# A change to a kernel

A Trainium2 kernel in raw Bass. Each change is traced through the code before it is run; then its result is given, and at the end why.

## The inputs

From the reference program:

~~~python
kernel_name = 'mk_gnn_resnorm_d4_gnn_r8_4827f5'
~~~

The reference program's inputs, by name, type and shape:

~~~text
x: float32 [1250, 768]
src: int32 [20000]
dst: int32 [20000]
edge_type_34: int32 [20000]
edge_weight1: float32 [20000, 1]
L0_gnn_W_ah: float32 [768, 768]
L0_gnn_b_ah: float32 [768]
L0_gnn_W0: float32 [768, 768]
L0_gnn_a_src0: float32 [4, 192]
L0_gnn_a_dst0: float32 [4, 192]
L0_gnn_b0: float32 [768]
L0_gnn_W1: float32 [768, 768]
L0_gnn_a_src1: float32 [4, 192]
L0_gnn_a_dst1: float32 [4, 192]
L0_gnn_b1: float32 [768]
L0_gnn_W2: float32 [768, 768]
L0_gnn_a_src2: float32 [4, 192]
L0_gnn_a_dst2: float32 [4, 192]
L0_gnn_b2: float32 [768]
L0_gnn_W_out: float32 [2304, 768]
L0_gnn_b_out: float32 [768]
L1_gnn_W: float32 [768, 768]
L1_gnn_b: float32 [768]
L2_gnn_W: float32 [64, 64]
L2_gnn_attn_l: float32 [1, 12, 64]
L2_gnn_attn_r: float32 [1, 12, 64]
L2_gnn_W_res: float32 [64, 64]
L3_gnn_W_rel: float32 [34, 768, 768]
L3_gnn_W_root: float32 [768, 768]
L3_gnn_b_rgcn: float32 [768]
L3_gnn_W_gcn: float32 [768, 768]
L3_gnn_b_gcn: float32 [768]
~~~

## The kernel

This version passes the check below. Parts that the changes do not touch are left out, as marked.

~~~python
from contextlib import ExitStack, contextmanager
import concourse.bass as bass
from concourse import mybir
F32 = mybir.dt.float32
F32R = mybir.dt.float32r
BF16 = mybir.dt.bfloat16
I32 = mybir.dt.int32
U16 = mybir.dt.uint16
ALU = mybir.AluOpType
ACT = mybir.ActivationFunctionType
AX = mybir.AxisListType.X
P = 128
N = 1250
NT = (N + P - 1) // P
# ... lines 15 to 27 left out
NONE = -1.0e30
# ... lines 29 to 33 left out
class Steps:
    def __init__(self, eng, sem, carrier=None):
        self.eng, self.sem, self.base, self.k, self.carrier = eng, sem, 0, 0, carrier
    def __call__(self, ins):
        ins.then_inc(self.sem, 1)
        self.k += 1
        self.eng.wait_ge(self.sem, self.base + self.k)
# ... lines 41 to 43 left out
    def wait(self):
        self.eng.wait_ge(self.sem, self.base + self.k)
    def carry(self):
        self.eng.sem_inc(self.carrier, 1)
    @contextmanager
    def loop(self, times, per):
        start = self.base + self.k
        with self.eng.Fori(0, times) as i:
# ... lines 52 to 55 left out
def build(nc, a, out):
    ctx = ExitStack()
    with ctx:
        def sb(name, shape, dt=F32):
            return ctx.enter_context(nc.sbuf_tensor(name, shape, dt))
        def sem(name):
            return ctx.enter_context(nc.semaphore(name))
# ... lines 63 to 80 left out
        ident = sb("ident", [P, P])
# ... lines 82 to 91 left out
        lr = sb("lr", [P, 240])
        invs = sb("invs", [P, RT])
        with nc.sbuf_tensor("mask1", [P, NT * NP], BF16) as mask1, nc.sbuf_tensor("work", [P, WORK], F32) as work, \
# ... lines 95 to 103 left out
        ps = ctx.enter_context(nc.psum_tensor("ps", [P, 8, 512], F32))
        psf = ps[:, :, :].rearrange("p b n -> p (b n)")
# ... lines 106 to 119 left out
        def tile_rows(j):
            return N - j * P if isinstance(j, int) and j == NT - 1 else P
# ... lines 122 to 125 left out
        def meet(eng):
            meetings[eng] = meetings.get(eng, 0) + 1
            eng.drain().then_inc(met, 1)
            eng.wait_ge(met, 5 * meetings[eng])
# ... lines 130 to 134 left out
        class Dense:
            def __init__(self, name, rows, weights, w_at, rows_at, xt_at, bias=None, bias_at=None, beside=None, split=None, single=False, pieces=1, resident=False):
# ... lines 137 to 139 left out
                self.rows, self.w, self.K = rows, weights, len(rows)
# ... lines 141 to 158 left out
            def load(self, sp, parts=None):
                for r in range(self.K) if parts is None else parts:
                    sp.dma_start(self.w_at[r] if isinstance(self.w_at, list) else self.w_at[:, r * KC:(r + 1) * KC, :],
                                 self.w[r].rearrange("(c p) n -> p c n", p=P)).then_inc(self.w_in, 16)
                if self.bias is not None and (parts is None or 1 in parts):
                    sp.dma_start(self.bias_at, self.bias.rearrange("(a n) -> a n", a=1)).then_inc(self.w_in, 16)
            def load_piece(self, sp, c):
                sp.dma_start(self.w_at[:, c, :], self.w[0][c * P:(c + 1) * P, :]).then_inc(self.w_in, 16)
            def stream_tile(self, sp, j, u, rows=None):
                n = rows or tile_rows(j)
                sp.wait_ge(self.turned, self.b["turned"] + self.K * (j + 1))
                for r in range(self.K):
                    sp.dma_start(self.rows_at[0:n, u, r, :], self.rows[r][bass.ds(j * P, n), :]).then_inc(self.rows_in[u], 16)
# ... lines 172 to 184 left out
            def multiply(self, pe):
# ... lines 186 to 191 left out
                def turn(i, u, r):
# ... lines 193 to 197 left out
                    for c in range(KC):
                        last = pe.transpose(ps[:, 2 * (q % 2) + c // 3, (c % 3) * P:(c % 3 + 1) * P],
                                            self.rows_at[:, u, r, c * P:(c + 1) * P], ident[:, :])
# ... lines 201 to 224 left out
                if K == 1:
                    turn(0, 0, 0)
                    turn(0, 1, 0)
                    with pe.Fori(0, NT // 2 - 1) as i:
                        for u in range(2):
                            times(i, u)
                            turn(i + 1, u, 0)
                    for u in range(2):
                        times(NT // 2 - 1, u)
                else:
                    with pe.Fori(0, NT // 2) as i:
                        for u in range(2):
                            for r in range(K):
                                turn(i, u, r)
                            times(i, u)
            def multiply_resident(self, pe, rows, ready):
# ... lines 241 to 245 left out
                def turn(j):
# ... lines 247 to 249 left out
                    for c in range(KC):
                        last = pe.transpose(ps[:, 2 * (j % 2) + c // 3, (c % 3) * P:(c % 3 + 1) * P], rows(j)[:, c * P:(c + 1) * P], ident[:, :])
# ... lines 252 to 260 left out
                turn(0)
                for j in range(NT):
                    if j + 1 < NT:
                        turn(j + 1)
                    times(j)
            def multiply_single(self, pe, between):
# ... lines 267 to 270 left out
                def turn(j):
                    pe.wait_ge(self.rows_in[j % 2], self.b["rows_in"] + 16 * (j // 2 + 1))
                    for c in range(KC):
                        last = pe.transpose(ps[:, c // 3, (c % 3) * P:(c % 3 + 1) * P], self.rows_at[:, j % 2, 0, c * P:(c + 1) * P],
                                            ident[:, :])
# ... lines 276 to 286 left out
                turn(0)
                pe.wait_ge(self.w_in, self.b[self.pick] + 16 * (1 + (self.bias is not None)))
                for j in range(NT):
                    pe.wait_ge(self.taken, self.b["taken"] + j + 1)
                    if j + 1 < NT:
                        turn(j + 1)
                    times(j)
                    between(j)
            def take(self, act, i, u, col=None, step=None):
                K, j = self.K, 2 * i + u
                act.wait_ge(self.product, self.b["product"] + j + 1)
                for r in range(K):
# ... lines 299 to 310 left out
                    elif self.split is not None:
# ... lines 312 to 405 left out
        lr0 = [[lr[:, (2 * l + k) * 4 * NT:(2 * l + k + 1) * 4 * NT].rearrange("p (h j) -> p h j", h=4) for k in range(2)] for l in range(3)]
        lr2 = [lr[:, k * 12 * NT:(k + 1) * 12 * NT].rearrange("p (h j) -> p h j", h=12) for k in range(2)]
        s_vecs, s_hready, s_hread = sem("attention_vectors_in"), sem("h_tile_ready"), sem("h_tile_read")
        def sp_phase1(sp):
# ... lines 410 to 412 left out
            W_AH.load(sp)
# ... lines 414 to 416 left out
            W_H[0].load(sp)
# ... lines 418 to 424 left out
            for l in range(3):
                if l:
                    sp.wait_ge(W_AH.product, (W_AH if l == 1 else W_H[0]).all_products)
                    W_H[l].load(sp)
# ... lines 429 to 577 left out
        def pool_phase1(g, step):
            step(g.memset(ones[:, :], 1.0))
            g.sem_inc(s_const, 1)
            step(g.memset(ident[:, :], 0.0))
            step(g.affine_select(out=ident[:, :], in_=ident[:, :], compare_op=ALU.not_equal, fill=1.0,
# ... lines 583 to 619 left out
        counted = [psf[:, b * 512:b * 512 + CW] for b in (4, 0)]
# ... lines 621 to 626 left out
        def dve_compare(v, k, u):
# ... lines 628 to 630 left out
            v.tensor_tensor(oh_t[:, slots, :], iota[:, 0:P].unsqueeze(1).to_broadcast([P, GT, P]),
                            dr[:, :, 1].unsqueeze(2).to_broadcast([P, GT, P]), ALU.is_equal)
            v.tensor_tensor(oh_s[:, slots, NP:CW], iota[:, 0:R].unsqueeze(1).to_broadcast([P, GT, R]),
                            dr[:, :, 2].unsqueeze(2).to_broadcast([P, GT, R]), ALU.is_equal)
# ... lines 635 to 637 left out
        def dve_add(v, step, k, u=0):
# ... lines 639 to 657 left out
        turned_ps = [psf[:, 3 * 512 + u * NP:3 * 512 + (u + 1) * NP] for u in range(2)]
# ... lines 659 to 676 left out
        def dve_mask(v, step, j):
            row = crow[:, j % 2, :]
            v.wait_ge(s_row, j + 1)
            dg = row[:, j * P:(j + 1) * P]
            step(v.tensor_tensor(dg, dg, ident[:, :], ALU.add))
            v.sem_inc(s_crow, 1)
            step(v.tensor_scalar(mask1[:, j * NP:(j + 1) * NP], row, 0.0, NONE, ALU.is_equal, ALU.mult))
            v.sem_inc(s_rused, 1)
        def dve_mask2(v, step, j):
            c = ct[:, j * CW:j * CW + NP]
            step.count(v.tensor_scalar(c.bitcast(BF16), c, 0.0, NONE, ALU.is_equal, ALU.mult))
        def pe_phase3(pe):
# ... lines 689 to 691 left out
            with pe.Fori(0, NT // 2) as i:
                for u in range(2):
# ... lines 694 to 696 left out
                    for k, s in enumerate((0, 1, 2, 3, 4, 5, 6, 7, 8, 9) if u == 0 else (2, 3, 4, 5, 6, 7, 8, 9, 0, 1)):
                        if k == 8:
                            pe.wait_ge(s_cout, j + 2)
                        last = pe.transpose(turned_ps[u][:, s * P:(s + 1) * P], crow[:, u, s * P:(s + 1) * P], ident[:, :])
                    last.then_inc(s_cturn, 1)
            pe.wait_ge(s_cout, 2 + NT)
        def act_phase3(act):
            def row(j, u):
                act.wait_ge(s_cturn, j + 1)
                act.wait_ge(s_rused, j + 1)
                act.activation(crow[:, u, :], ct[:, bass.ds(j * CW, NP)], ACT.Copy).then_inc(s_row, 1)
            def turned(j, u):
                act.wait_ge(s_cturn, j + 3)
                act.activation(cnt3[:, :, bass.ds(j * P, P)], turned_ps[u].rearrange("p (s n) -> p s n", n=P), ACT.Copy)\
                   .then_inc(s_cout, 1)
            act.sem_inc(s_cout, 2)
            act_lr_rows(act, 1, att0.lrt)
            act.wait_ge(s_cta, 2 + BG)
            row(0, 0)
            act.wait_ge(s_deg, 1)
            act.activation(dinv[:, :], deg, ACT.Sqrt).then_inc(s_root, 1)
            with act.Fori(0, NT // 2 - 1) as i:
                for u in range(2):
                    row(2 * i + u + 1, 1 - u)
                    turned(2 * i + u, u)
            row(NT - 1, 1)
            turned(NT - 2, 0)
            turned(NT - 1, 1)
        def pe_lr_rows(pe, n):
            for k in range(2):
                last = pe.transpose(ps[0:12 * NT, 7, k * P:(k + 1) * P], lr[:, k * 12 * NT:(k + 1) * 12 * NT], ident[:, :])
            last.then_inc(att_sems[0][0], 1)
        def act_lr_rows(act, n, lrt):
            act.wait_ge(att_sems[0][0], n)
            act.activation(lrt[0:12 * NT, :], ps[0:12 * NT, 7, 0:2 * P], ACT.Copy).then_inc(att_sems[0][1], 1)
        def sp_lr_rows(sp, n, lrt):
            sp.wait_ge(att_sems[0][1], n)
            sp.dma_start(lrow_d.rearrange("(k p) n -> p k n", k=2), lrt[0:12 * NT, :].rearrange("p (k n) -> p k n", k=2))\
              .then_inc(att_sems[0][2], 16)
            sp.wait_ge(att_sems[0][2], 16 * n)
        att_sems = ([sem(f"att_{n}") for n in ("columns_turned", "columns_copied", "rows_stored")],
                    *([sem(f"att_{n}{u}") for u in range(k)] for n, k in (("l_row_in", 2), ("r_row_in", 2), ("shift_row_in", 2),
                                                                         ("features_in", 3), ("head_stored", 2))),
# ... lines 740 to 745 stand in the diff
            AHEAD = 4
            def __init__(self, turn, C, mask, columns, outs, isolated):
                self.turn = turn
                self.C, self.mask, self.columns, self.outs, self.isolated = C, mask, columns, outs, isolated
                self.narrow = C < P
                self.banks = 2 if self.narrow else 5
                self.b0 = 6 if self.narrow else 3
                self.tpb = NT // self.banks
                cv = Carve(work, WORK)
                if self.narrow:
                    cv(NT * D)
                self.Lb = [cv(N) for _ in range(2)]
                self.Rb = [cv(N)]
                self.lrt = cv(2 * P)
                self.Rb.append(cv(N))
                self.p = [cv(NP) for _ in range(3)]
                self.junk = cv(N)
                self.o = [cv(NT * C) for _ in range(2)]
                if self.narrow:
                    self.flat = cv(NP)[0:C + 1, :]
                    self.feat = lambda h, s: ft[:, s, h * (C + 1):(h + 1) * (C + 1)]
                else:
                    h5 = Carve(hbuf, NT * (D + 12))
                    self.slots = [h5(NT * (C + 1)).rearrange("p (j c) -> p j c", j=NT) for _ in range(3)]
                    self.feat = lambda h, s: self.slots[h % 3][:, s, :]
                self.l2, self.r4 = cv(24 * NT), cv(24 * NT)
                self.mh = [cv(NT) for _ in range(2)]
                self.y, self.z, self.M, self.c, self.den = (cv(NT) for _ in range(5))
                self.d = cv(NT)
                self.ones3 = cv(P, BF16, 3)
                self.ident = cv(P, BF16)
                self.turned = cv(P, BF16, 3 * NT)
                self.parts = [cv(3 * NT, BF16) for _ in range(2)]
                self.crow = [cv(NP, BF16, 3) for _ in range(2)]
                self.used = cv.at
                H, T = self.H, NT * self.H
                self.at = {"l_row": 8 * H, "r_row": 8 * H, "shift_row": 8 * H, "stored": 8 * H, "cols": 1, "max": T, "c": H, "c_out": 16 * H,
                           "relu": 3 * T, "add": 3 * T, "exp": 3 * T, "p": T, "agg": T, "free": 5 * H, "out": H}
                if not self.narrow:
                    self.at = {n: 0 for n in self.at}
                (self.rows, self.s_L, self.s_R, self.s_c_in, self.s_feat, self.s_stored, self.s_cols, self.s_max, self.s_c, self.s_c_out,
                 self.s_relu, self.s_add, self.s_exp, self.s_p, self.s_agg, self.s_free, self.s_out, self.s_flat, self.s_back,
                 self.s_primed) = att_sems
            def row(self, v):
                return lrow_d[v:v + NT, :].rearrange("j p -> (j p)")[0:N].partition_broadcast(P)
            def sp(self, sp, before=lambda: None):
                H = self.H
                def l_row(h):
                    if h >= 2:
                        sp.wait_ge(self.s_max, self.at["max"] + NT * (h - 1))
                    sp.dma_start(self.Lb[h % 2], self.row(self.columns[h][0])).then_inc(self.s_L[h % 2], 16)
                def r_row(h):
                    if h >= 2:
                        sp.wait_ge(self.s_relu, self.at["relu"] + 3 * NT * (h - 1))
                    sp.dma_start(self.Rb[h % 2], self.row(self.columns[h][1])).then_inc(self.s_R[h % 2], 16)
                def features(h, j0=0, j1=NT):
                    sp.dma_start(self.slots[h % 3][:, j0:j1, :],
                                 h_d[h // 4].rearrange("(j p) n -> p j n", p=P)[:, j0:j1, (h % 4) * 193:(h % 4 + 1) * 193])\
                      .then_inc(self.s_feat[h % 3], 16)
                def unit_done(q):
                    sp.wait_ge(self.s_agg, self.at["agg"] + (3 if self.narrow else 1) * (q + 1))
                def first_shift():
                    sp.wait_ge(first_turned[1], self.turn)
                    sp.dma_start(shift_d[0].rearrange("t (j p) -> (t j) p", p=P), self.turned).then_inc(self.s_c_out, 16)
                    sp.wait_ge(self.s_c_out, self.at["c_out"] + 16)
                    sp.dma_start(self.crow[0], shift_d[0]).then_inc(self.s_c_in[0], 16)
                def parts(h):
                    if not self.narrow:
                        return
                    if h:
                        sp.wait_ge(s_cols6, h)
                    for k, dram in enumerate((res_d, x2_d)):
                        sp.dma_start(parts6[:, k], dram.rearrange("(j p) n -> p j n", p=P)[:, :, h * 64:(h + 1) * 64]).then_inc(s_parts6, 16)
                def shift(h):
                    sp.wait_ge(self.s_c, self.at["c"] + h + 1)
                    sp.dma_start(shift_d[h].rearrange("t (j p) -> p t j", p=P), self.parts[h % 2].rearrange("p (t j) -> p t j", t=3),
                                 allow_slow_non_contiguous=True).then_inc(self.s_c_out, 16)
                    sp.wait_ge(self.s_c_out, self.at["c_out"] + 16 * (h + 1))
# ... lines 824 to 830 stand in the diff
                if not self.narrow:
                    for h in range(2):
                        for j in range(0, NT, 2):
                            features(h, j, j + 2)
                first_shift()
                l_row(2)
                shift(1)
                for h in range(H):
                    if h + 1 < H:
                        r_row(h + 1)
                    unit_done(NT * h + 1)
                    if h + 3 < H:
                        l_row(h + 3)
                    if h + 2 < H and not self.narrow:
                        for k in range(5):
                            unit_done(NT * h + 2 + k)
                            features(h + 2, 2 * k, 2 * k + 2)
                    parts(h)
                    if h + 2 < H:
                        shift(h + 2)
            def pool_rows(self, g, step):
                for h in range(self.H - 1):
                    g.wait_ge(self.s_out, self.at["out"] + h + 1)
                    self.columns_of_rows(g, step, h)
            def columns_of_rows(self, eng, step, h):
# ... lines 856 to 863 stand in the diff
                for h in range(self.H):
                    beside(h)
                    g.wait_ge(self.s_out, self.at["out"] + h + 1)
                    dram, h0 = self.outs[h]
                    g.dma_start(dram.rearrange("(j p) n -> p j n", p=P)[:, :, h0 * C:(h0 + 1) * C],
                                self.o[h % 2].rearrange("p (j c) -> p j c", j=NT)).then_inc(self.s_stored[h % 2], 16)
                for u in range(2):
                    g.wait_ge(self.s_stored[u], self.at["stored"] + 16 * (self.H // 2))
            def dve(self, v, step, before=lambda j: None):
                H, C = self.H, self.C
                def maximum(t):
# ... lines 875 to 886 stand in the diff
                def shifts(h):
                    m, r0 = self.mh[h % 2], self.columns[h][1]
                    v.wait_ge(self.s_max, self.at["max"] + NT * (h + 1))
                    if self.isolated:
                        step(v.tensor_scalar(self.y, m, 0.1 * NONE, -NONE, ALU.is_lt, ALU.mult))
                        step(v.tensor_tensor(m, m, self.y, ALU.add))
                    step(v.tensor_tensor(self.z, m, lr[:, r0:r0 + NT], ALU.add))
                    step(v.scalar_tensor_tensor(self.M, self.z, SLOPE, self.z, ALU.mult, ALU.max))
                    step(v.scalar_tensor_tensor(self.c, self.M, -1.25, self.r4[:, r0:r0 + NT], ALU.mult, ALU.add))
                    if h >= 2:
                        v.wait_ge(self.s_c_out, self.at["c_out"] + 16 * (h - 1))
                    b = [self.parts[h % 2][:, k * NT:(k + 1) * NT] for k in range(3)]
                    step(v.tensor_copy(b[0], self.c))
                    step(v.tensor_tensor(self.d, self.c, b[0], ALU.subtract))
                    step(v.tensor_copy(b[1], self.d))
                    v.tensor_tensor(b[2], self.d, b[1], ALU.subtract).then_inc(self.s_c, 1)
                def weigh(q):
                    p = self.p[q % 3]
                    v.wait_ge(self.s_exp, self.at["exp"] + 3 * (q + 1))
                    v.scalar_tensor_tensor(p[:, 0:N], p[:, 0:N], 1.0, cnt3[:, q % NT, 0:N], ALU.min, ALU.mult).then_inc(self.s_p, 1)
                def evict(h):
                    if self.narrow:
                        v.wait_ge(self.s_back, h + 1)
                    else:
                        v.wait_ge(self.s_agg, self.at["agg"] + NT * (h + 1))
                    if h >= 2 and self.narrow:
                        v.wait_ge(s_cols6, h - 1)
                    elif h >= 2:
                        v.wait_ge(self.s_stored[h % 2], self.at["stored"] + 16 * (h // 2))
                    acc = ps[:, self.b0:self.b0 + self.banks, 0:self.tpb * (C + 1)].rearrange("p b (t c) -> p b t c", c=C + 1)
                    den = self.den.rearrange("p (b t) -> p b t", b=self.banks)
                    o = self.o[h % 2].rearrange("p (b t c) -> p b t c", b=self.banks, c=C)
                    step(v.tensor_scalar(den, acc[:, :, :, C], TINY, None, ALU.max if self.narrow else ALU.add))
                    step(v.reciprocal(self.den, self.den))
                    for b in range(self.banks):
                        ins = v.tensor_tensor(o[:, b], acc[:, b, :, 0:C], den[:, b].unsqueeze(2).to_broadcast([P, self.tpb, C]), ALU.mult)
                        ins.then_inc(self.s_free, 1)
                    v.wait_ge(self.s_free, self.at["free"] + self.banks * (h + 1))
                    v.sem_inc(self.s_out, 1)
                step.count(v.tensor_scalar(self.l2, lr[:, 0:24 * NT], SLOPE, None, ALU.mult))
                step.count(v.tensor_scalar(self.r4, lr[:, 0:24 * NT], 0.25, None, ALU.mult))
                for p in self.p:
                    step.count(v.memset(p[:, N:NP], 0.0))
                step.count(v.tensor_copy(self.ident, ident[:, :]))
# ... lines 931 to 937 left out
                late = 3 if self.narrow else 0
                for q in range(NT * H):
# ... lines 940 to 946 left out
                    if self.narrow and q >= 2 * NT and q % (2 * NT) == late + 4:
                        stats6(v, step, q // NT - 1)
                evict(H - 1)
                if self.narrow:
# ... lines 951 to 953 left out
            def pe(self, pe):
                H, C = self.H, self.C
                def add(q):
# ... lines 957 to 959 left out
                    def piece(b, c0, c1):
# ... lines 961 to 963 left out
                        pe.matmul(ps[:, b, 0:c1 - c0], self.ones3, self.crow[h % 2][:, c0:c1], start=False, stop=True,
                                  skip_group_check=True).then_inc(self.s_add, 1)
                    return [lambda b=b, c0=c0, c1=c1: piece(b, c0, c1) for b, (c0, c1) in enumerate(self.CUTS)]
                def turn_back(h):
                    pe.wait_ge(self.s_flat, 3 * (h + 1))
                    if h:
                        pe.wait_ge(self.s_free, self.at["free"] + self.banks * h)
                    for dt in range(NT):
                        b, t = divmod(dt, self.tpb)
                        last = pe.transpose(ps[:, self.b0 + b, t * (C + 1):(t + 1) * (C + 1)], self.flat[:, dt * P:(dt + 1) * P],
                                            ident[0:C + 1, 0:C + 1])
                    last.then_inc(self.s_back, 1)
                def total(q):
                    h, s = divmod(q, NT)
                    adds = add(q + 2)
                    p = self.p[q % 3]
                    if s == 0 and not self.narrow:
                        pe.wait_ge(self.s_feat[h % 3], 16 * 5 * (h // 3 + 1))
                    pe.wait_ge(self.s_p, self.at["p"] + q + 1)
                    if self.narrow:
                        for k, n0 in enumerate(range(0, NP, 512)):
                            n1 = min(NP, n0 + 512)
                            if s == 0 and h:
                                pe.wait_ge(self.s_flat, 3 * (h - 1) + k + 1)
                            last = pe.matmul(ps[0:C + 1, 3 + k, 0:n1 - n0], self.feat(h, s), p[:, n0:n1], start=(s == 0), stop=(s == NT - 1))
                            last.then_inc(self.s_agg, 1)
                            adds[k]()
                        if s == 1 and h:
                            turn_back(h - 1)
                        return
                    for dt in range(NT):
                        b, t = divmod(dt, self.tpb)
                        if s == 0 and t == 0 and h:
                            pe.wait_ge(self.s_free, self.at["free"] + self.banks * (h - 1) + b + 1)
                        last = pe.matmul(ps[:, self.b0 + b, t * (C + 1):(t + 1) * (C + 1)], p[:, dt * P:(dt + 1) * P], self.feat(h, s),
                                         start=(s == 0 and t == 0), stop=(s == NT - 1), skip_group_check=True)
                        if dt == NT - 1:
                            last.then_inc(self.s_agg, 1)
                        if dt in (1, 4, 7):
                            adds[dt // 3]()
                pe.wait_ge(self.s_c, self.at["c"] + 1)
                pe.transpose(ps[0:3 * NT, 7, 448:512].bitcast(BF16), self.parts[0], self.ident).then_inc(first_turned[0], 1)
                for q in range(2):
                    for piece in add(q):
                        piece()
                for q in range(NT * H):
# ... lines 1010 to 1015 stand in the diff
                      .then_inc(self.s_primed, 1)
            def act(self, act):
                H = self.H
                def relu(q, b):
                    if q >= NT * H:
                        return
                    h, s = divmod(q, NT)
                    c0, c1 = self.CUTS[b]
                    if s == 0 and b == 0:
                        act.wait_ge(self.s_R[h % 2], self.at["r_row"] + 16 * (h // 2 + 1))
                    col = self.columns[h][0] + s
                    if q:
                        act.wait_ge(self.s_exp, self.at["exp"] + 3 * (q - 1) + b + 1)
                    act.activation(ps[:, b, 0:c1 - c0], self.Rb[h % 2][:, c0:c1], ACT.Relu, bias=lr[:, col:col + 1]).then_inc(self.s_relu, 1)
                def exponent(q, b):
                    h, s = divmod(q, NT)
                    c0, c1 = self.CUTS[b]
                    col = self.columns[h][0] + s
                    if b == 0 and q >= 3:
                        act.wait_ge(self.s_agg, self.at["agg"] + (3 if self.narrow else 1) * (q - 2))
                    act.wait_ge(self.s_add, self.at["add"] + 3 * q + b + 1)
                    act.activation(self.p[q % 3][:, c0:c1], ps[:, b, 0:c1 - c0], ACT.Exp, bias=self.l2[:, col:col + 1], scale=1.0 - SLOPE)\
                       .then_inc(self.s_exp, 1)
                def sums_out(h, k):
                    if k == 0 and h:
                        act.wait_ge(self.s_back, h)
                    act.wait_ge(self.s_agg, self.at["agg"] + 3 * (NT * (h + 1) - 1) + k + 1)
                    n0, n1 = 512 * k, min(NP, 512 * (k + 1))
                    act.activation(self.flat[:, n0:n1], ps[0:self.C + 1, 3 + k, 0:n1 - n0], ACT.Copy).then_inc(self.s_flat, 1)
                act.wait_ge(self.s_primed, 6 if self.narrow else 3)
                act.wait_ge(self.s_cols, self.at["cols"] + 1)
                for b in range(3):
                    relu(0, b)
                act.wait_ge(first_turned[0], self.turn)
                act.activation(self.turned, ps[0:3 * NT, 7, 448:512].bitcast(BF16), ACT.Copy).then_inc(first_turned[1], 1)
                for q in range(NT * H):
                    turn = self.narrow and q >= NT and q % NT == 1
                    exponent(q, 0)
                    if turn:
# ... lines 1055 to 1057 left out
                    if turn:
                        sums_out(q // NT - 1, 1)
                    exponent(q, 2)
                    if turn:
# ... lines 1062 to 1064 left out
                if self.narrow:
# ... lines 1066 to 1075 left out
        def store_tiles(g, step, ready, slots, dst, stored, before=0):
# ... lines 1077 to 1108 left out
        def sp_wout(sp):
# ... lines 1110 to 1129 left out
            conv1.dense.load(sp)
# ... lines 1131 to 1186 left out
        class Convolution:
            def __init__(self, turn, rows, weight, bias, x_dram, out_dram):
                self.bias, self.out_dram, self.n = bias, out_dram, turn
# ... lines 1190 to 1192 left out
                self.dense = Dense("conv", [rows], [weight], work[:, 3 * KC * D:4 * KC * D].rearrange("p (c n) -> p c n", c=KC),
                                   xp(2 * D).rearrange("p (u r n) -> p u r n", u=2, r=1),
                                   xp(2 * D).rearrange("p (u c n) -> p u c n", u=2, c=KC),
                                   split=(whi, wlo, xhi, xlo, (conv_sems["w_split"], conv_sems["x_low"]), turn))
# ... lines 1197 to 1207 left out
                self.at = turn * NT
                self.at2 = turn * (NT + 2)
                self.norm = Norm()
            def sp(self, sp):
                self.dense.stream(sp)
                sp.dma_start(self.brow, self.bias.partition_broadcast(P)).then_inc(self.s_b_in, 16)
                with sp.Fori(0, NT // 2) as i:
                    for u in range(2):
                        j = 2 * i + u
                        sp.wait_ge(self.s_emptied, self.at2 + j + 1)
                        sp.dma_start(self.xs[:, u, :], self.x_dram[bass.ds(j * P, P), :]).then_inc(self.x_in[u], 16)
# ... lines 1219 to 1288 left out
                        step(v.tensor_tensor(z, z, self.xs[:, u, :], ALU.add))
                        v.sem_inc(self.s_emptied, 1)
                        if not last:
                            low_column(j + 2, u)
                        self.norm.vector(v, step, z, j)
                        v.sem_inc(self.s_ready, 1)
                pair(0, first=True)
                with step.loop(NT // 2 - 2, 2 * (2 + Norm.VSTEPS)) as i:
                    pair(i + 1)
                pair(NT // 2 - 1, last=True)
            def pool(self, g, step):
                store_tiles(g, step, self.s_ready, self.z, self.out_dram, self.stored, self.at)
        conv1 = Convolution(0, x1_d, a["L1_gnn_W"], a["L1_gnn_b"], x1_d, x2_d)
        c5 = Carve(work, WORK)
        wbd = c5(2 * P)
        rows5 = c5(2 * D).rearrange("p (u n) -> p u n", u=2)
        xt5 = c5(2 * D).rearrange("p (u c n) -> p u c n", u=2, c=KC)
        res5 = c5(2 * D).rearrange("p (u n) -> p u n", u=2)
        avecs5 = [c5(D) for _ in range(2)]
        prod5 = c5(D)
        s_w5, s_w5z, s_ones5 = sem("wbd_in"), sem("wbd_zero"), sem("ones5")
        s_rows5, s_res5 = two("rows5_in"), two("res_stored")
        s_turn5, s_take5, s_prod5, s_free5 = sem("turned5"), sem("taken5"), sem("product5"), sem("free5")
        ft = hbuf[:, 0:NT * (D + 12)].rearrange("p (j n) -> p j n", j=NT)
        def pool_heads(g, step):
            step(g.memset(wbd, 0.0))
            g.sem_inc(s_w5z, 1)
            step(g.memset(hbuf[:, 0:NT * (D + 12)], 1.0))
            g.sem_inc(s_ones5, 1)
        def sp_heads(sp):
            for vec, name in zip(avecs5, ("L2_gnn_attn_l", "L2_gnn_attn_r")):
                sp.dma_start(vec, a[name].rearrange("o h c -> (o h c)").partition_broadcast(P)).then_inc(s_vecs, 16)
            sp.wait_ge(s_w5z, 1)
            for q in range(2):
                for k, w in ((0, a["L2_gnn_W"]), (1, a["L2_gnn_W_res"])):
                    sp.dma_start(wbd[64 * q:64 * q + 64, k * P + 64 * q:k * P + 64 * q + 64], w).then_inc(s_w5, 16)
            with sp.Fori(0, NT // 2) as i:
                for u in range(2):
                    j = 2 * i + u
# ... lines 1328 to 1333 stand in the diff
                    j = 2 * i + u
                    v.wait_ge(s_free5, 2 * j + 4)
                    project(v, step, hbuf[:, bass.ds(j * (D + 12), D + 12)].rearrange("p (h c) -> p h c", h=12)[:, :, 0:64],
                            avecs5, prod5, lr2, j, 12)
        def pe_heads(pe):
# ... lines 1339 to 1345 stand in the diff
                    for c in range(KC):
                        last = pe.transpose(ps[:, 2 * u + c // 3, (c % 3) * P:(c % 3 + 1) * P], rows5[:, u, c * P:(c + 1) * P], ident[:, :])
                    last.then_inc(s_turn5, 1)
                for u in range(2):
                    pe.wait_ge(s_take5, 2 * i + u + 1)
                    for hf in range(2):
                        pe.wait_ge(s_free5, 2 * (2 * i + u) + hf + 1)
                        for c in range(3):
                            last = pe.matmul(ps[:, 4 + 2 * hf + c // 2, (c % 2) * 2 * P:(c % 2 + 1) * 2 * P],
                                             xt5[:, u, 3 * hf + c, :], wbd, start=True, stop=True)
                        last.then_inc(s_prod5, 1)
        def act_heads(act, step):
            act.wait_ge(s_ones5, 1)
            for u in range(2):
                act.sem_inc(s_res5[u], 16)
            with step.loop(NT // 2, 4) as i:
                for u in range(2):
                    j = 2 * i + u
                    act.wait_ge(s_turn5, j + 3)
                    act.wait_ge(s_prod5, 2 * j + 1)
                    act.activation(xt5[:, u].rearrange("p (a b) n -> p a (b n)", a=2), ps[:, 2 * u:2 * u + 2, 0:HALF], ACT.Copy)\
                       .then_inc(s_take5, 1)
                for u in range(2):
                    j = 2 * i + u
                    act.wait_ge(s_res5[u], 16 * (i + 1))
                    for hf in range(2):
                        act.wait_ge(s_prod5, 2 * j + hf + 3)
                        for b, n in ((0, 2), (1, 1)):
                            blocks = ps[:, 4 + 2 * hf + b, 0:n * 2 * P].rearrange("p (c k m) -> p c k m", k=2, m=P)
                            head = 6 * hf + 4 * b
                            act.activation(hbuf[:, bass.ds(j * (D + 12) + head * 65, 65 * 2 * n)].rearrange("p (c h m) -> p c h m", h=2, m=65)[:, :, :, 0:64],
                                           blocks[:, :, 0, :].rearrange("p c (h m) -> p c h m", h=2), ACT.Copy)
                            ins = act.activation(res5[:, u, head * 64:head * 64 + n * P].rearrange("p (c m) -> p c m", m=P),
                                                 blocks[:, :, 1, :], ACT.Copy)
                        step(ins)
                        act.sem_inc(s_free5, 1)
                    act.dma_start(res_d[bass.ds(j * P, P), :], res5[:, u, :]).then_inc(s_res5[u], 16)
            for u in range(2):
                act.wait_ge(s_res5[u], 16 * (NT // 2 + 1))
        z6 = work[:, 0:NT * D].rearrange("p (j n) -> p j n", j=NT)
        m6 = Carve(mask1[:, :].bitcast(F32), NT * NP // 2)
        parts6 = m6(2 * NT * 64).rearrange("p (k j c) -> p k j c", k=2, j=NT)
# ... lines 1388 to 1393 left out
        def stats6(v, step, h):
# ... lines 1395 to 1397 left out
            for j in range(NT):
                step.count(v.bn_stats(st6[:, j, 3 * (h - 1):3 * (h + 1)], z6[:, j, 64 * (h - 1):64 * (h + 1)]))
        att2 = Attention(2, D // 12, mask2v, [(h * NT, (12 + h) * NT) for h in range(12)], None, True)
        def self_loops(v, step, op):
            for j in range(NT):
                blk = cnt3[:, j, j * P:(j + 1) * P]
                step.count(v.tensor_tensor(blk, blk, ident[:, :], op))
# ... lines 1405 to 1408 left out
        def dve_root(v, step):
# ... lines 1410 to 1418 left out
            for j in range(NT):
                z = z6[:, j, :]
                v.tensor_scalar(z, z, mv6[:, j, 0:1], root6[:, j:j + 1], ALU.subtract, ALU.mult).then_inc(s_ready6, 1)
            v.wait_ge(s_bias6, 16)
            for j in range(NT):
                v.wait_ge(W_ROOT.product, W_ROOT.b["product"] + j + 3)
                v.tensor_tensor(halves(hbuf[:, j * D:(j + 1) * D]), W_ROOT.psum(j % 2), halves(brow6), ALU.add).then_inc(W_ROOT.emptied, 1)
# ... lines 1426 to 1432 left out
        def act_root(act):
# ... lines 1434 to 1436 left out
            for j in range(NT):
                W_ROOT.take(act, j // 2, j % 2)
        def pool_root(g, step):
            for j in range(NT):
                g.wait_ge(s_ready6, j + 1)
                step.carry()
                g.dma_start(x3_d[j * P:(j + 1) * P, :], z6[:, j, :]).then_inc(s_st6[j % 2], 16)
# ... lines 1444 to 1452 left out
        W_ROOT = Dense("root", [x3_d], [a["L3_gnn_W_root"]], w6, None, xt7, resident=True)
# ... lines 1454 to 1503 left out
        def pe_rel(pe):
            W_ROOT.multiply_resident(pe, lambda j: z6[:, j, :], s_ready6)
            pe.sem_inc(s_prod7, 2)
            def turn(u, gathers, k):
# ... lines 1508 to 1510 left out
                for c in range(KC):
                    last = pe.transpose(ps[:, 2 * (u % 2) + c // 3, (c % 3) * P:(c % 3 + 1) * P], rows7[:, u % GW, 0, c * P:(c + 1) * P], ident[:, :])
# ... lines 1513 to 1526 left out
            for k in range(2):
                turn(k, 1, k)
            pe.wait_ge(W_ROOT.emptied, W_ROOT.b["emptied"] + NT + 2)
            whole = (RT - 2) // GW
            with pe.Fori(0, whole) as i:
                for u in range(GW):
                    turn(u + 2, i + 1 + (u + 2) // GW, GW * i + u + 2)
                    messages(GW * i + u, u)
            for k in range(whole * GW, RT):
                if k + 2 < RT:
                    turn(k + 2, (k + 2) // GW + 1, k + 2)
                messages(k, k % GW)
        def act_rel(act, step):
            act_root(act)
            act.wait_ge(W_ROOT.product, W_ROOT.all_products)
# ... lines 1542 to 1615 left out
        def dve_sum(v, step):
            v.tensor_copy(rows8, drec3[:, :, 3]).then_inc(s_idx8, 1)
            def select(k, u):
                if not isinstance(k, int) or k >= 2:
                    v.wait_ge(s_sum8, k - 1)
                v.tensor_tensor(sel8[:, GT * u:GT * (u + 1), :], iota[:, 0:P].unsqueeze(1).to_broadcast([P, GT, P]),
                                drec3[:, bass.ds(GT * k, GT), 1].unsqueeze(2).to_broadcast([P, GT, P]), ALU.is_equal).then_inc(s_sel8, 1)
# ... lines 1623 to 1626 left out
                step(v.tensor_tensor(t, ps[:, 2 * u:2 * u + 2, 0:HALF], t, ALU.add))
                v.sem_inc(s_add8, 1)
            for k in range(2):
                select(k, k)
            for k in range(2):
                add(k, k)
                select(k + 2, k)
            with step.loop((BG - 4) // 2, 2) as i:
                for u in range(2):
                    add(2 * i + 2 + u, u)
                    select(2 * i + 4 + u, u)
            for k in range((BG - 4) // 2 * 2 + 2, BG):
                add(k, k % 2)
                if k + 2 < BG:
                    select(k + 2, k % 2)
        def sp_h1(sp):
            sp.dma_start(h1_d.rearrange("(j p) n -> p j n", p=P), hbuf[:, 0:NT * D].rearrange("p (j n) -> p j n", j=NT)).then_inc(s_h1, 16)
            sp.wait_ge(s_h1, 16)
        block = ctx.enter_context(nc.Block())
        @block.sync
        def _(sp):
            sp_phase1(sp)
            sp_lr_rows(sp, 1, att0.lrt)
            def counts_stored():
                sp.wait_ge(s_inv, 1)
                sp.dma_start(inv_d.rearrange("(j p r) c -> p j (r c)", p=P, r=R), inv).then_inc(s_invd, 16)
                sp.wait_ge(s_cta, 2 + BG)
                for u in range(2):
                    sp.wait_ge(s_h[u], 16 * (3 * NT // 2 + 1))
            att0.sp(sp, counts_stored)
            sp.wait_ge(s_invd, 16)
            for c in range(KC):
                W_OUT[0].load_piece(sp, c)
            meet(sp)
            sp_wout(sp)
            meet(sp)
            conv1.sp(sp)
            meet(sp)
# ... lines 1665 to 1672 stand in the diff
            meet(sp)
            sp_h1(sp)
            meet(sp)
            conv3.sp(sp)
            meet(sp)
        @block.tensor
        def _(pe):
            pe_phase1(pe)
            pe_phase3(pe)
            att0.pe(pe)
            meet(pe)
            for d in W_OUT:
                d.multiply(pe)
            meet(pe)
            conv1.pe(pe)
# ... lines 1688 to 1693 stand in the diff
            pe_rel(pe)
            meet(pe)
            pe_sum(pe)
            meet(pe)
            meet(pe)
            conv3.pe(pe)
            meet(pe)
        @block.scalar
        def _(act):
            step = Steps(act, act_step)
            act_phase1(act, step)
            act_phase3(act)
            att0.act(act)
            meet(act)
            act_wout(act, step)
            meet(act)
            conv1.act(act, step)
            meet(act)
            act_heads(act, step)
            meet(act)
            act_lr_rows(act, 2, att2.lrt)
            att2.act(act)
            act_rel(act, step)
            meet(act)
            meet(act)
            meet(act)
            conv3.act(act, step)
            meet(act)
        @block.vector
        def _(v):
            step = Steps(v, dve_step, dve_carrier)
            dve_phase1(v, step)
            dve_phase3(v, step)
            v.wait_ge(s_recs, 32)
            for u in range(2):
                v.wait_ge(s_h[u], 16 * (3 * NT // 2 + 1))
            att0.dve(v, step, lambda j: dve_mask(v, step, j))
            meet(v)
# ... lines 1732 to 1738 left out
            att2.dve(v, step)
            v.sem_inc(W_ROOT.emptied, 2)
# ... lines 1741 to 1751 left out
        def _(g):
# ... lines 1753 to 1764 left out
            att2.pool_rows(g, step)
# ... lines 1766 to 1773 left out
_OUTS = [((N, D), "float32")]
def kernel(**inputs):
# ... lines 1776 to 1789 left out
    o = nc.dram_tensor("out_0", (N, D), _mybir.dt.float32, kind="ExternalOutput").ap()
# ... lines 1791 to 1793 left out
~~~

## The check

Each version is built for the chip and then run in the instruction-level simulator with its race detector on. The run must end, and the outputs must be finite and agree with the reference within bounds. A version can fail by a data race, a semaphore race, a deadlock, NaN or inf, wrong values, a read of memory that it has not written, or a refusal by the build. The simulator fills memory that was never written with NaN and refuses most reads of bytes that still belong to an earlier tile. The race detector takes semaphore waits and drains, with what follows from them, as order. Queue order serves between TensorE's matmuls and transposes, except in the row-tile case below; on another engine it does not order a compute instruction's write after an earlier compute instruction's read, whatever the distance. It also counts as data races, when nothing orders them, two engines on one PSUM bank and 32-partition quadrant, reads included; two matmuls from different row tiles of one tiling mode into one bank and quadrant; and two Pool instructions in which different Q7 cores both read or both write the same 16 partitions, the cores being counted from each operand's start partition. A wait on an engine's compute instruction covers its earlier compute instructions. Most reads of SBUF or PSUM bytes last written under another tensor's name are refused, padding included.

## Change 1, to the kernel above

~~~diff
--- before.py
+++ after.py
@@ -740,6 +740,7 @@
                     *(sem(f"att_{n}") for n in (
                         "columns_ready", "maxima_taken", "shift_ready", "shift_stored", "relu_ready", "shift_added", "exp_ready",
                         "weights_ready", "summed", "sums_free", "head_ready", "sums_copied", "turned_back", "banks_primed")))
+        first_spread = sem("att_first_l_row_spread")
         first_turned = [sem("att_first_shift_turned"), sem("att_first_shift_copied")]
         class Attention:
             H, CUTS = 12, [(0, 418), (418, 834), (834, N)]
@@ -824,7 +825,8 @@
                     if h >= 2:
                         sp.wait_ge(self.s_add, self.at["add"] + 3 * NT * (h - 1))
                     sp.dma_start(self.crow[h % 2], shift_d[h]).then_inc(self.s_c_in[h % 2], 16)
-                l_row(0)
+                if not self.narrow:
+                    l_row(0)
                 r_row(0)
                 l_row(1)
                 before()
@@ -856,8 +858,7 @@
                 o = self.o[h % 2].rearrange("p (j c) -> p j c", j=NT)
                 eng.wait_ge(s_parts6, 32 * (h + 1))
                 step(eng.tensor_tensor(o, o, parts6[:, 0], ALU.add))
-                step(eng.tensor_scalar(o, o, 0.0, None, ALU.max))
-                step(eng.tensor_tensor(z6[:, :, h * 64:(h + 1) * 64], o, parts6[:, 1], ALU.add))
+                step(eng.tensor_tensor(z6[:, :, h * 64:(h + 1) * 64], o, parts6[:, 1], ALU.max))
                 eng.sem_inc(s_cols6, 1)
             def pool(self, g, beside=lambda h: None):
                 C = self.C
@@ -875,12 +876,16 @@
                     if t >= NT * H:
                         return
                     h, j = divmod(t, NT)
-                    if j == 0:
-                        v.wait_ge(self.s_L[h % 2], self.at["l_row"] + 16 * (h // 2 + 1))
+                    row = self.Lb[h % 2]
+                    if t < NT and self.narrow:
+                        v.wait_ge(first_spread, 1)
+                        row = psf[:, 3 * 512:3 * 512 + N]
+                    elif j == 0:
+                        v.wait_ge(self.s_L[h % 2], self.at["l_row"] + 16 * (h // 2 + 1 - (self.narrow and h % 2 == 0)))
                     if t:
                         v.wait_ge(self.s_max, self.at["max"] + t)
                     step.carry()
-                    v.tensor_tensor_reduce(self.junk, self.mask[:, j, 0:N], self.Lb[h % 2], 1.0, NONE, ALU.add, ALU.max,
+                    v.tensor_tensor_reduce(self.junk, self.mask[:, j, 0:N], row, 1.0, NONE, ALU.add, ALU.max,
                                            self.mh[h % 2][:, j:j + 1]).then_inc(self.s_max, 1)
                     if j == NT - 1:
                         shifts(h)
@@ -1010,6 +1015,12 @@
                     total(q)
                 if self.narrow:
                     turn_back(H - 1)
+            def spread_first(self, pe):
+                c0 = self.columns[0][0]
+                for j in range(NT):
+                    last = pe.matmul(psf[:, 3 * 512 + j * P:3 * 512 + (j + 1) * P], lr[:, c0 + j:c0 + j + 1].to_broadcast([P, P]), ident[:, :],
+                                     start=True, stop=True)
+                last.then_inc(first_spread, 1)
             def prime(self, pe):
                 for b in range(3):
                     pe.matmul(ps[:, b, :], ones[0:1, :], ident[0:1, :].unsqueeze(1).to_broadcast([1, 4, P]), start=True, stop=True)\
@@ -1328,6 +1339,9 @@
                     sp.wait_ge(s_turn5, j + 1)
                     sp.dma_start(rows5[:, u, :], x2_d[bass.ds(j * P, P), :]).then_inc(s_rows5[u], 16)
         def dve_heads(v, step):
+            v.wait_ge(s_w5, 64)
+            step(v.tensor_tensor(wbd[:, P:2 * P], wbd[:, P:2 * P], ident[:, :], ALU.add))
+            v.sem_inc(s_w5, 16)
             v.wait_ge(s_vecs, 128)
             with step.loop(NT // 2, 8) as i:
                 for u in range(2):
@@ -1339,7 +1353,7 @@
             pe.sem_inc(s_turn5, 2)
             pe.sem_inc(s_prod5, 2)
             pe.sem_inc(s_free5, 2)
-            pe.wait_ge(s_w5, 64)
+            pe.wait_ge(s_w5, 80)
             with pe.Fori(0, NT // 2) as i:
                 for u in range(2):
                     pe.wait_ge(s_rows5[u], 16 * (i + 1))
@@ -1665,8 +1679,7 @@
             sp_heads(sp)
             meet(sp)
             sp_lr_rows(sp, 2, att2.lrt)
-            W_ROOT.load(sp)
-            att2.sp(sp)
+            att2.sp(sp, lambda: W_ROOT.load(sp))
             sp_rel(sp)
             meet(sp)
             conv3.dense.load(sp)
@@ -1688,6 +1701,7 @@
             meet(pe)
             pe_heads(pe)
             meet(pe)
+            att2.spread_first(pe)
             pe_lr_rows(pe, 2)
             att2.prime(pe)
             att2.pe(pe)
~~~

### Trace

1. Hunks in order.
   - Hunk 1 adds semaphore `first_spread`.
   - Hunk 2 skips `l_row(0)` for the narrow attention (att2), touching `Lb[0]` and `s_L[0]`.
   - Hunk 3 merges two Pool steps into one `ALU.max` against `parts6[:, 1]`.
   - Hunk 4 makes `maximum(t)` for t < 10 of att2 wait on `first_spread` and read `psf[:, 1536:2786]`. It also shifts the even-head wait on `s_L`.
   - Hunk 5 adds `spread_first`: ten matmuls into `psf` from column 1536.
   - Hunk 6 adds `ident` to `wbd[:, P:2P]` on Vector and adds 16 to `s_w5`.
   - Hunk 7 makes PE wait for 80.
   - Hunk 8 moves `W_ROOT.load(sp)` into `before`.
   - Hunk 9 calls `att2.spread_first(pe)` after the meeting.

2. Does the merged step compute the same z? The old value is relu(o + res) + x2. The new one is max(o + res', x2), and relu(a) + x = max(a + x, x), so res' must be res + x2. `res_d` is filled from `blocks[:, :, 1, :]`, the product of `xt5` and `wbd[:, P:2P]`. That half holds W_res on the two 64-blocks of the diagonal, so adding the 128x128 identity gives x2 W_res + x2. Chunk index 3hf+c reads x2 columns (3hf+c)*128. The store column is head*64 with head = 6hf+4b, plus c'*128, which is 384hf + 256b + 128c' = (3hf+2b+c')*128. The columns match, so the algebra holds up to rounding.

3. Order on `wbd`. Pool clears it with `step(g.memset(wbd, 0.0))` and then `s_w5z`. sp waits for that and issues 4 DMAs of 16, which sum to 64. Vector's `v.wait_ge(s_w5, 64)` needs all four in full, since its own 16 comes later. Its `step(...)` increments and waits for the add, and only then runs `v.sem_inc(s_w5, 16)`. PE's 80 equals 64 + 16, the total, so no subset of increments can meet either wait. The extra step comes before `step.loop`, whose `start = self.base + self.k` takes it in. Both add inputs start at partition 0 in SBUF, and `ident` dates from phase 1. This place is in order.

4. Pool's `columns_of_rows`. The first step writes o and waits, and the second reads o and `parts6` and writes `z6`. `eng.sem_inc(s_cols6, 1)` still follows a completed step. `evict` for h >= 2 waits on `s_cols6`, and sp's reload of `parts6` waits `s_cols6` >= h, so both still cover the last read. The removed step carried no other wait, and the step count is kept by `Steps` itself.

5. `s_L[0]` counts. att0 leaves 6 loads of 16 = 96 = 8*H. In att2 the even loads are h = 2, 4, ..., 10, which makes five.
   - h=2: the wait is 96 + 16*(2-1) = 112, and the first load gives 112.
   - h=6: 96 + 16*3 = 144, after the third load.
   - h=10: 96 + 16*5 = 176, after the fifth.
   - Odd heads: h=1 waits for 112 on `s_L[1]`, and h=11 for 192 after six loads.

   At head 0, `Lb[0]` is not read. `l_row(2)` still waits for `s_max` 120+10, so nothing stalls and no load is missed.

6. What does `spread_first` compute? The stationary operand is column c0+j repeated 128 times and the moving one is `ident`, so out[m, n] = lr[n, c0+j] on every partition m. c0 is `columns[0][0]` = 0, and position j*128+n holds node j*128+n. That is the layout `row(v)` gives from `lrow_d`. A [P,1] broadcast is a step of 0 in the free dimension, and partitions still come from dim 0. Both operands are F32.

7. Could pad nodes bring NaN? Tile 9 has 98 real rows, and a NaN in lr[98:128, 9] would spoil the whole block, because the contraction sums NaN*0. `sp_heads` loads full 128-row tiles of `x2_d`, `project` derives lr from `hbuf`, and the same `hbuf` rows enter the aggregation matmul through `feat(h, s)` with all 128 partitions contracted. A NaN pad there would already make every sum NaN in the passing version, so the pads are finite, and so is lr derived from them.

8. PSUM placement. Ten blocks of 128 columns from 1536 put j=0..3 in bank 3, j=4..7 in bank 4 and j=8..9 in bank 5, and none crosses a bank. Each has `start=True`. That clears written bits over the bank but not the data (the Trainium skill, PSUM page), and no block accumulates, so earlier blocks keep their values. Vector reads columns 1536 to 2785, all written, with one PSUM input beside an SBUF mask; reading several banks in one instruction is allowed.

9. Who else is on banks 3 to 5 while Vector reads? Before: `pe_heads` and ACT's reads are closed off by `meet`, a drain plus a wait of 5 per meeting. During: `pe_lr_rows` and its ACT copy use bank 7, `prime`, relu and the adds use banks 0 to 2, and the first shift uses bank 7 at 448:512. The next user is `total(0)`, writing `ps[0:C + 1, 3 + k, ...]`. PE first waits `self.s_c` at +1. That increment is Vector's last instruction of `shifts(0)`, which follows `v.wait_ge(self.s_max, self.at["max"] + NT)`, meaning all ten reads of the spread row are done. t=10 onwards reads `Lb[1]`, `Lb[0]`. No overlap is left.

10. Is the wait on `first_spread` enough for all ten matmuls? The increment sits on the tenth, and matmuls complete in program order, as the tensor engine page of the Trainium skill states. PE reads `lr`, which Vector wrote in `dve_heads`. Whether a meeting follows on Vector lies in the left-out lines, but the printed sequences of sp, PE and ACT have one between heads and att2.

11. What did the old wait on `s_L[0]` give besides the row? It placed Vector's first `junk` and `mh` writes after the lr rows had been stored. Those bytes are carved separately from `lrt`, which ACT writes and sp reads. `mask2v` is written elsewhere, and a load by sp did not order Vector's own work. `s_max` waits for t >= 1 remain between successive `junk` writes.

12. Moved load. `before()` runs after `r_row(0)` and `l_row(1)`, and its DMAs still add to `w_in`. Those rows need `lrow_d`, closed by `sp.wait_ge(att_sems[0][2], 16 * n)` in `sp_lr_rows`. `W_ROOT` exists when the block body runs. `W_ROOT.load` has no wait inside, so no cycle arises. `spread_first` has no wait either, so `pe_lr_rows` behind it still reaches ACT and sp.

13. Weighing: no place followed above ends in a fault. The riskiest new access is Vector's read of banks 3 to 5 ahead of the aggregation there, closed by `pe.wait_ge(self.s_c, self.at["c"] + 1)`. Residual doubt lies in left-out lines and in the builder's acceptance of the broadcast stationary operand. The forecast is a pass.

Verdict before the run: it passes the check (chance of passing: 86 in 100).

### Result

The version was refused by the build.

~~~text
AssertionError: tensor_tensor on nc.gpsimd: max with in0 dt.float32, in1 dt.float32 and out dt.float32 has no Pool-engine datapath: with a floating-point out the Pool engine runs only pow, or add, subtract and mult on floating-point inputs (neuron-cc: NCC_IBIR766 "the Pool engine only supports pow/add/subtract/mult for float TensorTensor", or NCC_IXCG966 / NCC_IXCG083 when in0 is a 32- or 64-bit integer); use nc.vector.tensor_tensor
  line 1765, in build: @block.gpsimd
  line 1779, in _: att2.pool_rows(g, step)
  line 856, in pool_rows: self.columns_of_rows(g, step, h)
  line 861, in columns_of_rows: step(eng.tensor_tensor(z6[:, :, h * 64:(h + 1) * 64], o, parts6[:, 1], ALU.max))
~~~

## Trying a fix

The message refuses a Pool `tensor_tensor` whose operation is `max` with float32 inputs and output. Its calls run from `att2.pool_rows(g, step)` to the second step of `columns_of_rows`, which hunk 3 set to `ALU.max`. Before it Pool ran two adds and a `tensor_scalar` maximum. Step 2 proved the algebra and step 4 the order, but neither asked which engine has the operation. The single maximum needs Vector; restoring the three Pool steps would undo the fusion and the identity in `wbd`. `evict(h)` is the place: Vector has just waited there for all of `o` through `s_free`. Pool now waits for `s_cols6`, so what it runs next stays behind these heads. The last head is outside `pool_rows` and its call is likely in left-out Vector lines, so it is left alone. No other printed Pool line uses a tensor-tensor maximum.

~~~diff
--- before.py
+++ after.py
@@ -854,5 +854,5 @@
                 for h in range(self.H - 1):
                     g.wait_ge(self.s_out, self.at["out"] + h + 1)
-                    self.columns_of_rows(g, step, h)
+                    g.wait_ge(s_cols6, h + 1)
             def columns_of_rows(self, eng, step, h):
                 o = self.o[h % 2].rearrange("p (j c) -> p j c", j=NT)
@@ -929,4 +929,6 @@
                     v.wait_ge(self.s_free, self.at["free"] + self.banks * (h + 1))
                     v.sem_inc(self.s_out, 1)
+                    if self.narrow and h < H - 1:
+                        self.columns_of_rows(v, step, h)
                 step.count(v.tensor_scalar(self.l2, lr[:, 0:24 * NT], SLOPE, None, ALU.mult))
                 step.count(v.tensor_scalar(self.r4, lr[:, 0:24 * NT], 0.25, None, ALU.mult))
~~~

Vector accepts the maximum, and each head still raises `s_cols6` once. `parts(h)` needs `s_cols6` at h, the maxima of head h + 1 and unit NT * h + 1, all of which precede `evict(h)`, so Vector's wait on `s_parts6` should close no cycle. Risks are the left-out call for the last head, the left-out step bookkeeping, and a fault in `spread_first` that the refusal hid. A pass remains likely. Chance of passing: 77 in 100.

The patched version failed with a data race.

~~~text
PsumBankConflict: PSUM bank conflict (core 0): PE WRITE(ps) and the earlier Activation READ(ps) both use PSUM bank 7, partitions 0-31, and nothing orders them: the earlier instruction is Activation instruction #1266 and engine PE is only synchronized with Activation instructions through #1265. Two engines may not access one 2048-byte PSUM bank within the same 32-partition quadrant at the same time, reads included and whether or not their bytes overlap (here partitions 0-119 on Activation and 0-29 on PE): the bank is one single-ported RAM per partition and the hardware does not arbitrate. On trn2 the NEFF runs to completion and NRT reports TRAINIUM_NC_ERROR_TYPE_PSUM_COLLISION (NRT_EXEC_COMPLETED_WITH_ERR, code 1004), a colliding read can return corrupted data and a colliding Activation or DVE write is mostly dropped; measured for every pairing of a PE write, an Activation read or write and a DVE read or write in one block, clean across quadrants and across banks. Order the two with a semaphore wait, or put them on different banks. (neuron-cc's scheduler fences such pairs, in a pass c
~~~

### A second try, on top of the first

The Pool refusal is gone, and a race that it hid now shows. Activation's read of bank 7 over partitions 0-119 is `act_lr_rows`, whose operand is `ps[0:12 * NT, 7, 0:2 * P]`. PE's write over 0-29 is the first transpose in `att2.pe`, into `ps[0:3 * NT, 7, 448:512]`. Before change 1 its wait on `s_c` ordered them: `shifts(0)` followed maxima that waited for `l_row(0)`, and sp loaded that row only after ACT's copy raised `att_sems[0][1]` and the rows were stored. Hunk 4 replaced that wait by `first_spread`, raised by PE itself before `pe_lr_rows`. Steps 9 and 11 missed this lost order. A repair can bring ACT's copy back to PE. Waiting for `att_sems[0][1]` at 2 after `prime` does so and leaves Vector's early maxima free; att0 keeps its `l_row(0)` chain.

~~~diff
--- before.py
+++ after.py
@@ -1707,4 +1707,5 @@
             pe_lr_rows(pe, 2)
             att2.prime(pe)
+            pe.wait_ge(att_sems[0][1], 2)
             att2.pe(pe)
             pe_rel(pe)
~~~

ACT raises `att_sems[0][1]` once per call of `act_lr_rows`, so 2 is reached only by att2's copy. That copy needs only `pe_lr_rows`, issued earlier on PE, so no cycle arises. Every later PE write to bank 7 comes behind the wait, while `spread_first` and `prime` use other banks. The remaining risk is a later fault, in left-out lines or on Vector's new steps, that this race hid. Chance of passing: 84 in 100.

The patched version passed the check.

The pass confirms that Vector accepts the float32 maximum and that the wait before `att2.pe` orders bank 7; the patched version was not run on a chip. The patch cures both faults and keeps the fused maximum, but gives up Pool's work beside Vector for heads 0 to 10. Leaving the last head alone rested on left-out lines. Pool's new `s_cols6` wait was not tested alone, so its need is not proven.

## Why change 1 failed

Two rules decide the case. The first comes from the build's message: with a floating-point output, a Pool `tensor_tensor` runs only pow, or add, subtract and mult on floating-point inputs. The kernel before the change kept to it, since its maximum was a `tensor_scalar` against the constant 0.0.

The second is the Trainium skill's PSUM rule: two engines on one bank and 32-partition quadrant need a semaphore order, whatever columns they touch. Before the change, Vector's wait on `s_L[0]` supplied it indirectly.

On a chip. The build refuses this version, so no program exists and nothing reaches a chip.

The trace in hindsight. The forecast was wrong. Step 4 visited the failing line but checked only the order of accesses and the `s_cols6` count, and step 2 only the algebra. Neither asked whether Pool can run a two-tensor float32 maximum, though `att2.pool_rows(g, step)` fixed the engine.

The second fault showed once the build accepted the version. Step 9 listed both users of bank 7 without ordering them, and step 11 asked only what the replaced wait had given Vector's own writes. Step 13's "no place followed above ends in a fault" was therefore false for the Pool maximum and for bank 7. The patched version closes this with `pe.wait_ge(att_sems[0][1], 2)`.

To carry over. When a change gives Pool a `tensor_tensor` with a new ALU operation or new dtypes, check that combination against what Pool supports, apart from whether the algebra and the semaphores hold. When a wait is removed or replaced, list the accesses of every engine that it ordered, directly or through a chain of other waits. For PSUM, compare them by bank and 32-partition quadrant.
